# A change to a kernel

A Trainium2 kernel in raw Bass. Each change is traced through the code before it is run; then its result is given, and at the end why.

## The inputs

The reference program's inputs, by name, type and shape:

~~~text
L0_attn_a_x: float32 [16, 512, 128]
L0_attn_a_W_in: float32 [128, 512]
L0_attn_a_conv_w: float32 [4, 1, 256]
L0_attn_a_conv_b: float32 [256]
L0_attn_a_W_x: float32 [256, 96]
L0_attn_a_W_dt: float32 [64, 256]
L0_attn_a_b_dt: float32 [256]
L0_attn_a_A_log: float32 [256, 16]
L0_attn_a_D: float32 [256]
L0_attn_a_W_out: float32 [256, 128]
L0_attn_b_Wq: float32 [256, 128]
L0_attn_b_Wk: float32 [256, 128]
L0_attn_b_Wv: float32 [512, 128]
L0_attn_b_Wa: float32 [8, 128]
L0_attn_b_A_log: float32 [8]
L0_attn_b_dt_bias: float32 [8]
L0_attn_b_q_conv_w: float32 [256, 1, 4]
L0_attn_b_k_conv_w: float32 [256, 1, 4]
L0_attn_b_v_conv_w: float32 [512, 1, 4]
L0_attn_b_Wg: float32 [512, 128]
L0_attn_b_Wo: float32 [128, 512]
L0_attn_b_o_norm_w: float32 [64]
L0_ffn_gamma1: float32 [128]
L0_ffn_Wq: float32 [128, 128]
L0_ffn_bq: float32 [128]
L0_ffn_Wdown: float32 [128, 64]
L0_ffn_bdown: float32 [64]
L0_ffn_Wup: float32 [64, 256]
L0_ffn_bup: float32 [256]
L0_ffn_Wo: float32 [128, 128]
L0_ffn_bo: float32 [128]
L0_ffn_gamma2: float32 [128]
L0_ffn_Wg: float32 [128, 8]
L0_ffn_bg: float32 [8]
L0_ffn_We: float32 [8, 128, 128]
~~~

## The kernel

This version passes the check below. Parts that the changes do not touch are left out, as marked.

~~~python
import concourse.bass as bass
from concourse import mybir
from contextlib import ExitStack, contextmanager
F32 = mybir.dt.float32
BF16 = mybir.dt.bfloat16
ALU = mybir.AluOpType
ACT = mybir.ActivationFunctionType
AXX = mybir.AxisListType.X
P = 128
B = 16
T = 512
DM = 128
# ... lines 13 to 25 left out
RH = 8
RN = 32
RV = 64
# ... lines 29 to 60 left out
    def sb(name, shape, dt=F32):
        return ctx.enter_context(nc.sbuf_tensor(tag + name, shape, dt))
# ... lines 63 to 117 left out
def state_space(nc, x_in, x_out, w):
# ... lines 119 to 123 left out
    with layer_scope(nc) as ctx:
        sb, sem = alloc(nc, ctx)
# ... lines 126 to 161 left out
        hi_ready, rest_ready, mid_ready, upper_ready = sem("ss_hi_ready"), sem("ss_rest_ready"), sem("ss_mid_ready"), sem("ss_upper_ready")
# ... lines 163 to 201 left out
        def _(pool):
# ... lines 203 to 210 left out
            def body(post, mid, pre):
# ... lines 212 to 216 left out
                for n in range(ST):
                    if pre and n == 14:
                        pool.wait_ge(ln_ready, pre.count())
                        pool.tensor_tensor(dt[:, pre.slot, :, :], u[:, :, :], e[:, :, :], ALU.add).then_inc(dt_ready, 1)
# ... lines 221 to 232 left out
        def _(act):
# ... lines 234 to 248 left out
            def prepare(mid, pre, n):
# ... lines 250 to 270 left out
                if n == 11:
                    act.wait_ge(bc_ps, pre.count())
                    act.activation(bc_hi[:, :], ps[0:96, ODD, :], ACT.Copy).then_inc(hi_ready, 1)
                    act.wait_ge(hi_ready, pre.count())
                    act.activation(bc3[0:32, pre.slot, :], bc_hi[0:32, :], ACT.Copy)
                    act.wait_ge(rest_ready, pre.count())
                    act.activation(bc_mid[:, :], bc_r1[:, :], ACT.Copy).then_inc(mid_ready, 1)
# ... lines 278 to 307 left out
        def _(dve):
# ... lines 309 to 323 left out
            def scans(mid, n):
# ... lines 325 to 327 left out
                for k in range(n * CT, (n + 1) * CT):
# ... lines 329 to 331 left out
                    nc.vector.tensor_tensor_scan(state[:, k % RS, :], dA[:, k % RA, :], ps[:, DB + k % RB, :], 0.0,
                                                 ALU.mult, ALU.add).then_inc(scan_done, 1)
                    if k + RB < NK:
                        inflow(mid, k + RB)
            def finish(post, n):
                if n == 2:
                    dve.wait_ge(y_acc, post.count(NK))
                    for ct in range(CT):
                        last = nc.vector.scalar_tensor_tensor(out=y[:, ct, :], in0=h[:, post.slot, ct, :], scalar=d_skip[:, ct:ct + 1],
                                                              in1=ps[:, Y0 + ct, :], op0=ALU.mult, op1=ALU.add)
# ... lines 342 to 344 left out
                if n == 15:
# ... lines 346 to 348 left out
                    nc.vector.tensor_tensor(xn[:, :, :], xc[:, post.slot, :, :],
                                            ps[:, EVEN, :].rearrange("p (n d) -> p n d", n=NT), ALU.add).then_inc(xn_ready, 1)
            def statistics(pre):
# ... lines 352 to 356 left out
                nc.vector.tensor_scalar(var[:, :], mv[:, :, 1], LN_EPS, None, ALU.add).then_inc(var_ready, 1)
                link.end()
            def prepare(mid, pre, n):
                if n == 6:
                    for ct in range(CT):
                        dve.wait_ge(h_sig, pre.count(CT, ct + 1))
                        nc.vector.scalar_tensor_tensor(out=h[:, pre.slot, ct, :], in0=ps[:, EVEN + ct, :], scalar=conv_b[:, ct:ct + 1],
                                                       in1=sig[:, ct, :], op0=ALU.add, op1=ALU.mult).then_inc(h_ready, 1)
# ... lines 365 to 369 left out
                if n == 11:
                    dve.wait_ge(hi_ready, pre.count())
                    nc.vector.tensor_tensor(bc_r1[:, :], ps[0:96, ODD, :], bc_hi[:, :], ALU.subtract).then_inc(rest_ready, 1)
                if n == 12:
                    dve.wait_ge(mid_ready, pre.count())
# ... lines 375 to 484 left out
def feed_forward(nc, tag, x_in, x_out, w):
# ... lines 486 to 488 left out
    with layer_scope(nc) as ctx:
        sb, sem = alloc(nc, ctx, tag)
# ... lines 491 to 554 left out
        def _(pool):
# ... lines 556 to 575 left out
            def body(post, mid, pre):
# ... lines 577 to 591 left out
                if pre:
                    pool.wait_ge(z_ready, pre.count())
                    pool.tensor_tensor(zb[:, pre.slot, :, :], z[:, :, :], bc(bo[:, :].unsqueeze(1), P, NT, DM),
                                       ALU.add).then_inc(zb_ready, 1)
                if mid:
                    values(mid, 2)
                if post:
                    pool.wait_ge(xc_ready, post.count())
                    pool.wait_ge(xn_ready, post.count())
                    pool.tensor_tensor(xr[:, :, :], x1[:, :, :], xc[:, post.slot, :, :], ALU.add).then_inc(xr_ready, 1)
                if mid:
                    values(mid, 3)
                if post:
# ... lines 605 to 611 left out
                    pool.tensor_tensor(xn[:, :, :], xr[:, :, :], comb[:, :, :], ALU.add).then_inc(xn_ready, 1)
# ... lines 613 to 689 left out
        def _(dve):
# ... lines 691 to 698 left out
            def statistics(n, mid):
# ... lines 700 to 705 left out
                nc.vector.tensor_scalar(var[:, :], mv[:, :, 1], LN_EPS, None, ALU.add).then_inc(var_ready, 1)
            def normalised(n, mid):
# ... lines 708 to 713 left out
                nc.vector.tensor_scalar(ms[:, :], ms[:, :], RMS_EPS, None, ALU.add).then_inc(ms_ready, 1)
# ... lines 715 to 731 left out
            def weighted(n, tb):
                dve.wait_ge(p_ready, n.count(NT, tb + 1))
                mid_link(nc.vector.tensor_reduce(out=tot[:, tb, :], in_=s[:, tb, :, :], op=ALU.add, axis=AXX))
                mid_link(nc.vector.reciprocal(tot[:, tb, :], tot[:, tb, :]))
                dve.wait_ge(pv_ready, n.count(NT, tb + 1))
                nc.vector.tensor_reduce(out=attn[:, tb, :], in_=pv[:, tb % 2, :, :],
                                        op=ALU.add, axis=AXX).then_inc(o_done, 1)
# ... lines 739 to 745 left out
            def attended(n):
# ... lines 747 to 750 left out
                link(nc.vector.tensor_tensor(x1[:, :, :], ps[:, TURN, :].rearrange("p (n d) -> p n d", n=NT),
                                             zb[:, n.slot, :, :], ALU.add))
                norm_statistics(nc, link, x1, stats2, mv2)
                link(nc.vector.tensor_tensor(ms2[:, :], mv2[:, :, 0], mv2[:, :, 0], ALU.mult))
                link(nc.vector.tensor_tensor(ms2[:, :], ms2[:, :], mv2[:, :, 1], ALU.add))
                nc.vector.tensor_scalar(ms2[:, :], ms2[:, :], RMS_EPS, None, ALU.add).then_inc(ms2_ready, 1)
            def logits(n):
                dve.wait_ge(lg_ps, n.count())
                post_link(nc.vector.tensor_tensor(lg[:, :, :], ps[:, TURN, 0:NT * EX].rearrange("p (n e) -> p n e", n=NT),
                                                  bc(bg[:, :].unsqueeze(1), P, NT, EX), ALU.add))
# ... lines 761 to 763 left out
            def gates(n):
                dve.wait_ge(xn_ready, n.count())
                dve.wait_ge(eg_ready, n.count())
                post_link(nc.vector.tensor_reduce(out=gsum[:, :], in_=lg[:, :, :], op=ALU.add, axis=AXX))
                nc.vector.reciprocal(gsum[:, :], gsum[:, :]).then_inc(gates_ready, 1)
            def experts(n, tb):
                dve.wait_ge(mixed, n.count(2 * NT, 2 * tb + 2))
                nc.vector.tensor_reduce(out=comb[:, tb, :], in_=mix[:, tb % 2, :, :],
                                        op=ALU.add, axis=AXX).then_inc(summed, 1)
# ... lines 773 to 889 left out
def normalised_columns(nc, x_in, zt_d):
    with layer_scope(nc) as ctx:
        sb, sem = alloc(nc, ctx)
# ... lines 893 to 905 left out
            for a in range(2):
                sp.dma_start(xt[:, a, :, :], rows(x_in, a)).then_inc(x_loaded[a], 16)
            with sp.Fori(0, B // 2 - 1) as i:
                for a in range(2):
                    sp.wait_ge(z_ready, i * 2 + a + 1)
                    sp.dma_start(xt[:, a, :, :], rows(x_in, i * 2 + 2 + a)).then_inc(x_loaded[a], 16)
        @block.gpsimd
        def _(pool):
            link = Chain(pool, pool_step)
            link(pool.memset(ident[:, :], 0.0))
            diagonal(pool, link, ident[:, :], 0, [[-1, P]])
            link(pool.memset(zT[:, :, 0:PAD], 0.0))
            pool.memset(minus_half[:, :], -0.5).then_inc(consts_ready, 1)
            pool.wait_ge(consts_ready, 1)
            with pool.Fori(0, B) as i:
                pool.wait_ge(var_ready, i + 1)
                power(pool, rstd[:, :], var[:, :], minus_half[:, :]).then_inc(rstd_ready, 1)
        @block.vector
        def _(dve):
            link = Chain(dve, dve_step, 4)
            with dve.Fori(0, B // 2) as i:
                link.round(i)
                for a in range(2):
                    dve.wait_ge(x_loaded[a], i * 16 + 16)
                    norm_statistics(nc, link, xt[:, a, :, :], stats, mv)
                    nc.vector.tensor_scalar(var[:, :], mv[:, :, 1], LN_EPS, None, ALU.add).then_inc(var_ready, 1)
                    dve.wait_ge(rstd_ready, i * 2 + a + 1)
                    dve.wait_ge(zT_ps, i * 2 + a + 1)
                    normalise(nc, xt[:, a, :, :], z, mv, rstd).then_inc(z_ready, 1)
                link.end()
        @block.tensor
        def _(pe):
            pe.sem_inc(zT_ps, 1)
            pe.wait_ge(consts_ready, 1)
            with pe.Fori(0, B // 2) as i:
                for a in range(2):
                    pe.wait_ge(z_ready, i * 2 + a + 1)
                    pe.wait_ge(zT_ready, i * 2 + a + 1)
                    for tb in range(NT):
                        last = nc.tensor.transpose(ps[:, 0, tb * P:(tb + 1) * P], z[:, tb, :], ident[:, :])
                    last.then_inc(zT_ps, 1)
        @block.scalar
        def _(act):
            act.sem_inc(zT_ready, 1)
            for a in range(2):
                act.sem_inc(stored[a], 16)
            act.wait_ge(consts_ready, 1)
            with act.Fori(0, B // 2) as i:
                for a in range(2):
                    act.wait_ge(zT_ps, i * 2 + a + 2)
                    act.wait_ge(stored[a], i * 16 + 16)
                    act.activation(zT[:, a, PAD:PAD + T], ps[:, 0, :], ACT.Copy).then_inc(zT_ready, 1)
                    act.wait_ge(zT_ready, i * 2 + a + 2)
                    act.dma_start(zt_d[:, i * 2 + a, :], zT[:, a, :]).then_inc(stored[a], 16)
            for a in range(2):
                act.wait_ge(stored[a], B // 2 * 16 + 16)
def projections(nc, zt_d, k_d, q_d, d_d, v_d, w):
    NP = T // PCH
    assert NP == B
    KD, VD = RH * RN, RH * RV
    VT = P // B
    NV = PCH // VT
    REP = RN // J
    V0, D0, SS = 4, 6, 6
    with layer_scope(nc) as ctx:
        sb, sem = alloc(nc, ctx)
        wq, wk, wv = sb("pr_wq", [P, KD]), sb("pr_wk", [P, KD]), sb("pr_wv", [P, VD])
        cv, taps = sb("pr_cv", [P, TAPS, VD]), sb("pr_taps", [P, 2, HH, TAPS])
        u = sb("pr_u", [P, 2, 4, (PAD + PCH) * B])
        wa, wa_rep = sb("pr_wa", [P, RH]), sb("pr_wa_rep", [P, HH, J, RN])
        a_log, dt_b, a_exp = sb("pr_a_log", [P, HH]), sb("pr_dt_b", [P, HH]), sb("pr_a_exp", [P, HH])
        head_sum, spread = sb("pr_head_sum", [P, J, REP]), sb("pr_spread", [P, 4, J, RN])
        zb = sb("pr_zb", [P, B, PAD + PCH])
        zc = sb("pr_zc", [P, 2, (PAD + PCH) * B])
        sg = sb("pr_sg", [P, 4, 512])
        act_kq = sb("pr_act_kq", [P, 4, 512])
        sq = sb("pr_sq", [P, 4, 512])
        root, inv = sb("pr_root", [P, 512]), sb("pr_inv", [P, 512])
        kq = sb("pr_kq", [P, 2, 2, HH, B, TCH])
        du, de = sb("pr_du", [P, HH, 512]), sb("pr_de", [P, HH, 512])
        dec = sb("pr_dec", [P, 2, HH, B, TCH])
        vv, vs = sb("pr_vv", [P, NV, VD]), sb("pr_vs", [P, 2, VD])
        rest, parts = sb("pr_rest", [P, NV, VD]), sb("pr_parts", [P, PARTS, NV, VD], BF16)
        ps = ctx.enter_context(nc.psum_tensor("pr_ps", [P, 8, 512], F32))
        weights_in, pool_step, consts_ready, a_ready, taps_ready = sem("pr_weights_in"), sem("pr_pool_step"), sem("pr_consts_ready"), sem("pr_a_ready"), sem("pr_taps_ready")
        dve_step, root_ready = sem("pr_dve_step"), sem("pr_root_ready")
        z_in, z_ready = sem("pr_z_in"), sem("pr_z_ready")
        u_ps, u_ready, last_tap, conv_done = sem("pr_u_ps"), sem("pr_u_ready"), sem("pr_last_tap"), sem("pr_conv_done")
        kq_sig, kq_silu, kq_sq, ss_ps, inv_ready, inv_ps, kq_ready = sem("pr_kq_sig"), sem("pr_kq_silu"), sem("pr_kq_sq"), sem("pr_ss_ps"), sem("pr_inv_ready"), sem("pr_inv_ps"), sem("pr_kq_ready")
        d_ps, d_read, du_ready, de_ready, ln_ready, dl_ready, d_ready = sem("pr_d_ps"), sem("pr_d_read"), sem("pr_du_ready"), sem("pr_de_ready"), sem("pr_ln_ready"), sem("pr_dl_ready"), sem("pr_d_ready")
        v_ps, v_sig, v_ready = sem("pr_v_ps"), sem("pr_v_sig"), sem("pr_v_ready")
        hi_ready, rest_ready, mid_ready, lo_ready = sem("pr_hi_ready"), sem("pr_rest_ready"), sem("pr_mid_ready"), sem("pr_lo_ready")
        d_stored, kq_stored, v_stored = sem("pr_d_stored"), sem("pr_kq_stored"), sem("pr_v_stored")
        block = ctx.enter_context(nc.Block())
        NW = 5 + 2 * HH + 2 * J
        CONV = 4 * (TAPS - 1)
        def tapped(n, tap):
            return n // 2 * (CONV // 2) + tap * 2 + n % 2 + 1
        @block.sync
        def _(sp):
            for dst, src in ((wq[:, :], w["Wq"]), (wk[:, :], w["Wk"]), (wv[:, :], w["Wv"]), (wa[:, :], w["Wa"])):
                sp.dma_start(dst, src).then_inc(weights_in, 16)
            sp.dma_start(cv[:, :, :], bc(w["v_conv_w"].unsqueeze(0), P, TAPS, VD)).then_inc(weights_in, 16)
            for a, src in enumerate((w["q_conv_w"], w["k_conv_w"])):
                for h in range(HH):
                    sp.dma_start(taps[:, a, h, :], src[:, h * P:(h + 1) * P].rearrange("t p -> p t"),
                                 allow_slow_non_contiguous=True).then_inc(weights_in, 16)
            for j in range(J):
                sp.dma_start(a_log[RN * j:RN * (j + 1), :], bc(w["A_log"][j:j + 1, :], RN, HH)).then_inc(weights_in, 16)
                sp.dma_start(dt_b[RN * j:RN * (j + 1), :], bc(w["dt_bias"][j:j + 1, :], RN, HH)).then_inc(weights_in, 16)
            def body(post, mid, pre):
                if mid:
                    sp.wait_ge(d_ready, mid.count())
                    for c in range(2):
                        sp.dma_start(d_d[mid.index() * 2 + c], dec[:, c, :, :, :].rearrange("p h b t -> p (h b t)")).then_inc(d_stored, 16)
                    sp.wait_ge(kq_ready, mid.count(4))
                    for c in range(2):
                        for a, dst in enumerate((q_d, k_d)):
                            sp.dma_start(dst[mid.index() * 2 + c], kq[:, a, c, :, :, :].rearrange("p h b t -> p (h b t)")).then_inc(kq_stored, 16)
                    sp.wait_ge(lo_ready, mid.count(NV))
                    for part in range(PARTS):
                        for m in range(NV):
                            for h in range(HH):
                                sp.dma_start(v_d[part * HH + h, bass.ds(mid.index() * PCH + m * VT, VT)].rearrange("t (b j) v -> (t b) (j v)", j=J),
                                             parts[:, part, m, h * J * RV:(h + 1) * J * RV]).then_inc(v_stored, 16)
            pipelined(sp, body)
            sp.wait_ge(v_stored, NP * PARTS * NV * HH * 16)
            sp.wait_ge(kq_stored, NP * 4 * 16)
            sp.wait_ge(d_stored, NP * 2 * 16)
            for dst in (k_d, q_d, d_d):
                sp.dma_start(dst[2 * NP:2 * NP + 3], dst[0:3]).then_inc(d_stored, 16)
            sp.dma_start(v_d[:, T:T + PCH], v_d[:, 0:PCH]).then_inc(v_stored, 16)
            sp.wait_ge(d_stored, (NP * 2 + 3) * 16)
            sp.wait_ge(v_stored, (NP * PARTS * NV * HH + 1) * 16)
        @block.gpsimd
        def _(pool):
            link = Chain(pool, pool_step)
            link(pool.memset(head_sum[:, :, :], 1.0))
            link(pool.affine_select(out=head_sum[:, :, :], in_=head_sum[:, :, :], compare_op=ALU.is_ge, fill=0.0, base=0,
                                    pattern=[[-RN, J], [0, REP]], channel_multiplier=1))
            link(pool.affine_select(out=head_sum[:, :, :], in_=head_sum[:, :, :], compare_op=ALU.is_ge, fill=0.0, base=RN - 1,
                                    pattern=[[RN, J], [0, REP]], channel_multiplier=-1))
            link(pool.memset(spread[:, :, :, :], 0.0))
            for n in range(4):
                diagonal(pool, link, spread[:, n, :, :], -RN * n, [[-REP, J], [0, RN]])
            pool.memset(u[:, 0, :, 0:PAD * B], 0.0)
            pool.drain().then_inc(consts_ready, 1)
            def body(post, mid, pre):
                if mid:
                    if post:
# ... lines 1056 to 1066 stand in the diff
        @block.scalar
        def _(act):
            act.wait_ge(weights_in, NW * 16)
            act.activation(a_exp[:, :], a_log[:, :], ACT.Exp).then_inc(a_ready, 1)
            def value_sigmoid(n, m):
                act.wait_ge(v_ps, n.count(NV, m + 1))
                if m >= 2:
                    act.wait_ge(v_ready, n.count(NV, m - 1))
                act.activation(vs[:, m % 2, :], ps[:, V0 + m % 2, :], ACT.Sigmoid).then_inc(v_sig, 1)
            def body(post, mid, pre):
                if pre:
                    if mid:
                        act.wait_ge(z_ready, mid.count())
                    act.dma_start(zb[:, :, :], zt_d[:, :, bass.ds(pre.index() * PCH, PAD + PCH)]).then_inc(z_in, 16)
                if mid:
                    value_sigmoid(mid, 0)
                    for n in range(4):
                        act.wait_ge(conv_done, mid.count(CONV, tapped(n, TAPS - 2)))
                        act.activation(sg[:, n, :], ps[:, n, :], ACT.Sigmoid).then_inc(kq_sig, 1)
                    for n in range(4):
                        act.wait_ge(kq_silu, mid.count(4, n + 1))
                        act.activation(sq[:, n, :], act_kq[:, n, :], ACT.Square).then_inc(kq_sq, 1)
                    value_sigmoid(mid, 1)
                if pre:
                    act.wait_ge(z_in, pre.count(16))
                    act.activation(zc[:, pre.slot, :].rearrange("p (t b) -> p b t", b=B), zb[:, :, :], ACT.Copy).then_inc(z_ready, 1)
                if mid:
                    act.wait_ge(ss_ps, mid.count())
                    act.activation(root[:, :], ps[:, SS, :], ACT.Sqrt).then_inc(root_ready, 1)
                    act.wait_ge(du_ready, mid.count())
                    act.activation(de[:, :, :], de[:, :, :], ACT.Exp, scale=-1.0).then_inc(de_ready, 1)
                    act.wait_ge(de_ready, mid.count())
                    act.activation(de[:, :, :], de[:, :, :], ACT.Ln, bias=1.0).then_inc(ln_ready, 1)
                if mid:
                    act.wait_ge(dl_ready, mid.count())
                    if post:
                        act.wait_ge(d_stored, post.count(2 * 16))
                    for h in range(HH):
                        last = act.activation(dec[:, :, h, :, :].rearrange("p c b t -> p c t b"),
                                              du[:, h, :].rearrange("p (c t b) -> p c t b", b=B, c=2), ACT.Exp,
                                              scale=-1.0)
                    last.then_inc(d_ready, 1)
                if pre:
                    if post:
                        act.wait_ge(conv_done, post.count(CONV))
                    if mid:
                        act.activation(u[:, pre.slot, :, 0:PAD * B], u[:, mid.slot, :, PCH * B:(PAD + PCH) * B], ACT.Copy)
                    act.wait_ge(u_ps, pre.count())
                    for pair in range(2):
                        for n in (2 * pair, 2 * pair + 1):
                            act.activation(u[:, pre.slot, n, PAD * B:(PAD + PCH) * B], ps[:, n, :], ACT.Copy).then_inc(u_ready, 1)
                        for n in (2 * pair, 2 * pair + 1):
                            act.wait_ge(u_ready, pre.count(4, n + 1))
                            act.activation(ps[:, n, :], ps[:, n, :], ACT.Copy,
                                           scale=taps[:, n // HH, n % HH, TAPS - 1:TAPS]).then_inc(last_tap, 1)
                if mid:
                    value_sigmoid(mid, 2)
                    value_sigmoid(mid, 3)
            pipelined(act, body)
        @block.vector
        def _(dve):
            dve.wait_ge(weights_in, NW * 16)
            dve.wait_ge(consts_ready, 1)
            nc.vector.tensor_tensor(cv[:, :, :], cv[:, :, :], bc(wv[:, :].unsqueeze(1), P, TAPS, VD), ALU.mult)
            nc.vector.tensor_copy(wa_rep[:, :, :, :], bc(wa[:, :].rearrange("p (h j) -> p h j", h=HH).unsqueeze(3), P, HH, J, RN)).then_inc(taps_ready, 1)
            dve.wait_ge(a_ready, 1)
            link = Chain(dve, dve_step, 3)
            def values(n, m, before):
                if before:
                    dve.wait_ge(rest_ready, before.count(NV, m + 1))
                dve.wait_ge(v_sig, n.count(NV, m + 1))
                nc.vector.tensor_tensor(vv[:, m, :], vs[:, m % 2, :], ps[:, V0 + m % 2, :], ALU.mult).then_inc(v_ready, 1)
            def apply_taps(pre, pair):
                for tap in range(TAPS - 1):
                    for n in (2 * pair, 2 * pair + 1):
                        if tap == 0:
                            dve.wait_ge(last_tap, pre.count(4, n + 1))
                        else:
                            dve.wait_ge(conv_done, pre.count(CONV, tapped(n, tap - 1)))
                        nc.vector.scalar_tensor_tensor(out=ps[:, n, :], in0=u[:, pre.slot, n, tap * B:(tap + PCH) * B],
                                                       scalar=taps[:, n // HH, n % HH, tap:tap + 1], in1=ps[:, n, :],
                                                       op0=ALU.mult, op1=ALU.add).then_inc(conv_done, 1)
            def body(post, mid, pre):
                if mid:
# ... lines 1151 to 1157 left out
                    nc.vector.tensor_scalar(du[:, 0, :], ps[:, D0, :], dt_b[:, 0:1], None, ALU.add).then_inc(d_read, 1)
                    link(nc.vector.tensor_scalar(du[:, 1, :], ps[:, D0 + 1, :], dt_b[:, 1:2], None, ALU.add))
# ... lines 1160 to 1164 left out
                    link(nc.vector.tensor_scalar(inv[:, :], root[:, :], 1e-6, None, ALU.add))
                    nc.vector.reciprocal(inv[:, :], inv[:, :]).then_inc(inv_ready, 1)
                    dve.wait_ge(ln_ready, mid.count())
                    link(nc.vector.scalar_tensor_tensor(out=du[:, :, :], in0=du[:, :, :], scalar=0.0, in1=de[:, :, :],
                                                        op0=ALU.max, op1=ALU.add))
# ... lines 1170 to 1239 left out
def recurrence(nc, k_d, q_d, d_d, v_d, sq_d):
# ... lines 1241 to 1250 left out
    with layer_scope(nc) as ctx:
        sb, sem = alloc(nc, ctx)
# ... lines 1253 to 1357 left out
        def _(dve):
# ... lines 1359 to 1363 left out
            link(nc.vector.tensor_reduce(out=own[:, :], in_=own8[:, :, :, :].rearrange("p x a m -> p m (x a)"), op=ALU.add, axis=AXX))
            link(nc.vector.tensor_reduce(out=key_rows[:, :], in_=own[:, :], op=ALU.add, axis=AXX))
            nc.vector.tensor_scalar(key_rows[:, :], key_rows[:, :], -0.5, 0.5, ALU.mult, ALU.add).then_inc(masks_ready, 1)
# ... lines 1367 to 1375 left out
            def add(i, s, h, p):
# ... lines 1377 to 1380 left out
                nc.vector.tensor_tensor(arg[:, h, c0:c1].rearrange("p (b w) -> p b w", b=n),
                                        faded[:, h, c0:c1].rearrange("p (b w) -> p b w", b=n),
                                        ps[:, b0:b0 + n, 0:XW], ALU.add).then_inc(arg_ready, 1)
            own_part(0, 0, 0)
            with dve.Fori(0, T // SR // ROUNDS) as turns:
                for i in (turns * ROUNDS + u for u in range(ROUNDS)):
                    for s in range(SR):
                        add(i, s, 0, 0)
                        own_part(i, s, 1)
                        add(i, s, 0, 1)
                        add(i, s, 1, 0)
                        own_part(i, s + 1, 0)
                        add(i, s, 1, 1)
# ... lines 1394 to 1506 left out
def outputs(nc, x_in, x_out, zt_d, sq_d, w):
    VD = RH * RV
    NVT = VD // P
    OT, WO = 4, 6
    with layer_scope(nc) as ctx:
        sb, sem = alloc(nc, ctx)
        ident, minus_half = sb("po_ident", [P, P]), sb("po_minus_half", [P, NT, RH])
        wg, wo, onorm = sb("po_wg", [P, VD]), sb("po_wo", [P, NVT, DM]), sb("po_onorm", [P, 1])
        xt, xn, zT = sb("po_xt", [P, NT, DM]), sb("po_xn", [P, NT, DM]), sb("po_zT", [P, 2, T])
        s, e, o2 = sb("po_s", [P, 2, NT, VD]), sb("po_e", [P, NT, VD]), sb("po_o2", [P, NT, VD])
        o, eg, y = sb("po_o", [P, 2, NT, VD]), sb("po_eg", [P, NT, VD]), sb("po_y", [P, 2, NT, VD])
        ssum, rms = sb("po_ssum", [P, NT, RH]), sb("po_rms", [P, NT, RH])
        oT = sb("po_oT", [P, 2, VD])
# ... lines 1520 to 1596 left out
        def _(dve):
# ... lines 1598 to 1601 left out
            def body(post, mid, pre):
# ... lines 1603 to 1612 left out
                if mid:
                    dve.wait_ge(o2_ready, mid.count())
                    link(nc.vector.tensor_reduce(out=ssum[:, :, :], in_=o2[:, :, :].rearrange("p n (h v) -> p n h v", v=RV),
                                                 op=ALU.add, axis=AXX))
                    nc.vector.tensor_scalar(ssum[:, :, :], ssum[:, :, :], 1.0 / RV, 1e-5, ALU.mult, ALU.add).then_inc(ss_ready, 1)
# ... lines 1618 to 1620 left out
                if post:
# ... lines 1622 to 1624 left out
                    nc.vector.tensor_tensor(xn[:, :, :], ps[:, WO + post.slot, :].rearrange("p (n d) -> p n d", n=NT), xt[:, :, :],
                                            ALU.add).then_inc(xn_ready, 1)
# ... lines 1627 to 1709 left out
~~~

## The check

Each version is built for the chip and then run in the instruction-level simulator with its race detector on. The run must end, and the outputs must be finite and agree with the reference within bounds. A version can fail by a data race, a semaphore race, a deadlock, NaN or inf, wrong values, a read of memory that it has not written, or a refusal by the build. The simulator fills memory that was never written with NaN and refuses most reads of bytes that still belong to an earlier tile.

## Change 1, to the kernel above

~~~diff
--- before.py
+++ after.py
@@ -1056,11 +1056,11 @@
                         pool.wait_ge(v_stored, post.count(PARTS * NV * HH * 16))
                     for m in range(NV):
                         pool.wait_ge(v_ready, mid.count(NV, m + 1))
-                        pool.tensor_copy(parts[:, 0, m, :], vv[:, m, :]).then_inc(hi_ready, 1)
+                        pool.tensor_tensor(parts[:, 0, m, :], vv[:, m, :], vv[:, m, :], ALU.max).then_inc(hi_ready, 1)
                         pool.wait_ge(hi_ready, mid.count(NV, m + 1))
                         pool.tensor_tensor(rest[:, m, :], vv[:, m, :], parts[:, 0, m, :], ALU.subtract).then_inc(rest_ready, 1)
                         pool.wait_ge(rest_ready, mid.count(NV, m + 1))
-                        pool.tensor_copy(parts[:, 1, m, :], rest[:, m, :]).then_inc(mid_ready, 1)
+                        pool.tensor_tensor(parts[:, 1, m, :], rest[:, m, :], rest[:, m, :], ALU.max).then_inc(mid_ready, 1)
                         pool.wait_ge(mid_ready, mid.count(NV, m + 1))
                         pool.tensor_tensor(parts[:, 2, m, :], rest[:, m, :], parts[:, 1, m, :], ALU.subtract).then_inc(lo_ready, 1)
             pipelined(pool, body)
~~~

### Trace

1. The diff has two hunks' worth of edits, both in the Pool body of `projections`.
   - First: `pool.tensor_copy(parts[:, 0, m, :], vv[:, m, :])` becomes a `tensor_tensor` with `vv[:, m, :]` twice and `ALU.max`. It still writes `parts` part 0 and increments `hi_ready`.
   - Second: `pool.tensor_copy(parts[:, 1, m, :], rest[:, m, :])` becomes the same form over `rest[:, m, :]`. It still writes `parts` part 1 and increments `mid_ready`.
   - No semaphore, wait, slot, allocation or PSUM bank changes.

2. Shapes. `NP = T // PCH` with `assert NP == B` gives PCH = 512/16 = 32. VT = 128/16 = 8, so NV = 4. VD = 8*64 = 512. `vv` and `rest` are [128, 4, 512] F32, and `parts` is BF16 with PARTS leading. Every operand of both new instructions is [128, 512], with unit step and start partition 0. For m = 3 the slice `vv[:, 3, :]` covers elements 1536 to 2047 of 2048, so it stays inside the tensor. All three operands of each instruction agree in shape.

3. Engine and memory. Is any operand in PSUM, which GpSimd cannot touch? `vv`, `rest` and `parts` all come from `sb(...)`, so they are SBUF. The PSUM product is formed on VectorE in `values`. Closed.

4. Is `max` with a bf16 output legal on Pool? The output cast already occurs in a `tensor_tensor`: `pool.tensor_tensor(parts[:, 2, m, :], rest[:, m, :], parts[:, 1, m, :], ALU.subtract)` takes F32 and BF16 inputs and writes BF16. The new form has two F32 inputs, which is less mixed. The Trainium skill's GPSIMD engine-selection table names elementwise add/mul/max on a tile as GPSIMD work that is merely about 2× slower than VectorE. That treats max as a speed question and lists no prohibition, though it does not list opcodes the builder accepts. It is not an accumulation, so no low-precision reduction arises. A small doubt about the builder remains.

5. Value. For finite x, max(x, x) = x in fp32, and the write then rounds to BF16. Could the high part differ from the copy's rounding? Both convert an fp32 value on output. Even a different last bit would be absorbed: `rest` is computed from the stored `parts[:, 0, m, :]`, and part 2 from the stored part 1. The three parts still sum to `vv` to the same order. A signed zero is harmless. Exact wrapping integer behaviour concerns only 32-bit integer dtypes, not these. Closed.

6. Ordering by hand, first trip, m = 0. DVE's `values` increments `v_ready`, and Pool waits `mid.count(NV, 1)`, which is 1. The max reads `vv[:, 0, :]`, writes part 0, and `hi_ready` becomes 1. Pool waits 1, subtracts into `rest`, and `rest_ready` becomes 1. After that wait the second max reads `rest`, and `mid_ready` becomes 1 and is waited before the last subtract. At m = 3 the thresholds are 4. On a middle trip, say trip 8 counted from 1, they run from 29 to 32, and on trip 16 from 61 to 64. One increment per m is kept in every case.

7. Can the second read of `vv` race with DVE's next write? DVE waits `rest_ready` at `before.count(NV, m + 1)` before writing `vv[:, m, :]`. That increment follows Pool's wait on `hi_ready`, carried by the max itself, so both source reads have completed. In the next trip, `parts` is rewritten after `v_stored` at `post.count(PARTS * NV * HH * 16)`. The new part-0 write stands behind that same wait, and SP's stores wait on `lo_ready`.

8. Does the second read of `rest` add a hazard? Its writer is the Pool subtract just waited on through `rest_ready`. The next write to the same `rest[:, m, :]` comes a trip later on Pool, after `mid_ready` was waited. Closed.

9. Port contention. A two-input GpSimd instruction time-multiplexes its read port and can block a VectorE instruction that has two SBUF inputs. The lock only delays, and every consumer waits on a semaphore. The cross-quadrant hang concerns VectorE instructions, and all starts here are partition 0. This lengthens time only.

10. Weighing. No race, count or value fault was found. The riskiest new access is the doubled read of `vv[:, m, :]`, closed by `dve.wait_ge(rest_ready, before.count(NV, m + 1))`. The remaining risk is a builder refusal of `max` on Pool, which nothing printed supports. The forecast is that the version passes, somewhat slower.

Verdict before the run: it passes the check (chance of passing: 93 in 100).

### Result

The version was refused by the build.

~~~text
AssertionError: tensor_tensor on nc.gpsimd: max with in0 dt.float32, in1 dt.float32 and out dt.bfloat16 has no Pool-engine datapath: with a floating-point out the Pool engine runs only pow, or add, subtract and mult on floating-point inputs (neuron-cc: NCC_IBIR766 "the Pool engine only supports pow/add/subtract/mult for float TensorTensor", or NCC_IXCG966 / NCC_IXCG083 when in0 is a 32- or 64-bit integer); use nc.vector.tensor_tensor
  line 1040, in projections: @block.gpsimd
  line 1066, in _: pipelined(pool, body)
  line 95, in pipelined: body(None, first, first.near(1))
  line 1059, in body: pool.tensor_tensor(parts[:, 0, m, :], vv[:, m, :], vv[:, m, :], ALU.max).then_inc(hi_ready, 1)
~~~

## Trying a fix

The message says that the Pool engine has no datapath for `max` with float32 `in0` and `in1` and a bfloat16 `out`; with a floating-point output it runs only pow, or add, subtract and mult on floating-point inputs. Line 1059, which change 1 rewrote, asks for `ALU.max` over `vv[:, m, :]` twice into the BF16 `parts`. The build stops there, while `body` is traced for its second call in `pipelined`. The second rewritten line, over `rest[:, m, :]` into part 1, has the same dtypes and operation and would be refused next. A repair that keeps `tensor_tensor` on Pool needs a two-input operation that is supported and returns its input. Multiplying by a tile of 1.0 does so exactly before the BF16 write and keeps engine, operands and semaphores; moving to VectorE would change the ordering.

~~~diff
--- before.py
+++ after.py
@@ -987,4 +987,5 @@
         vv, vs = sb("pr_vv", [P, NV, VD]), sb("pr_vs", [P, 2, VD])
         rest, parts = sb("pr_rest", [P, NV, VD]), sb("pr_parts", [P, PARTS, NV, VD], BF16)
+        ones = sb("pr_ones", [P, VD])
         ps = ctx.enter_context(nc.psum_tensor("pr_ps", [P, 8, 512], F32))
         weights_in, pool_step, consts_ready, a_ready, taps_ready = sem("pr_weights_in"), sem("pr_pool_step"), sem("pr_consts_ready"), sem("pr_a_ready"), sem("pr_taps_ready")
@@ -1049,4 +1050,5 @@
             for n in range(4):
                 diagonal(pool, link, spread[:, n, :, :], -RN * n, [[-REP, J], [0, RN]])
+            link(pool.memset(ones[:, :], 1.0))
             pool.memset(u[:, 0, :, 0:PAD * B], 0.0)
             pool.drain().then_inc(consts_ready, 1)
@@ -1057,9 +1059,9 @@
                     for m in range(NV):
                         pool.wait_ge(v_ready, mid.count(NV, m + 1))
-                        pool.tensor_tensor(parts[:, 0, m, :], vv[:, m, :], vv[:, m, :], ALU.max).then_inc(hi_ready, 1)
+                        pool.tensor_tensor(parts[:, 0, m, :], vv[:, m, :], ones[:, :], ALU.mult).then_inc(hi_ready, 1)
                         pool.wait_ge(hi_ready, mid.count(NV, m + 1))
                         pool.tensor_tensor(rest[:, m, :], vv[:, m, :], parts[:, 0, m, :], ALU.subtract).then_inc(rest_ready, 1)
                         pool.wait_ge(rest_ready, mid.count(NV, m + 1))
-                        pool.tensor_tensor(parts[:, 1, m, :], rest[:, m, :], rest[:, m, :], ALU.max).then_inc(mid_ready, 1)
+                        pool.tensor_tensor(parts[:, 1, m, :], rest[:, m, :], ones[:, :], ALU.mult).then_inc(mid_ready, 1)
                         pool.wait_ge(mid_ready, mid.count(NV, m + 1))
                         pool.tensor_tensor(parts[:, 2, m, :], rest[:, m, :], parts[:, 1, m, :], ALU.subtract).then_inc(lo_ready, 1)
~~~

Mult on two float32 inputs is in the message's permitted list, and x times 1.0 is x. The new tile takes 2 KiB per partition, which should fit beside roughly 125 KiB in this layer. Its memset goes through `link`, which likely increments and waits on `pool_step`, so the later reads are ordered. Every per-trip count stays as it was. The small remaining risk is the left-out body of `Chain` or another build rule. Chance of passing: 93 in 100.

The patched version passed the check.

The run confirms that the build accepts `ALU.mult` on both lines and that the values agree; nothing was run on a chip. The patch cures the fault for the check and gives up `max`, the second read of the source and 2 KiB per partition for `ones`. "keeps engine, operands" is false: `in1` is now `ones[:, :]`. "second call", the space total and `link`'s wait rested on left-out lines.

## Why change 1 failed

Pool `tensor_tensor` is legal by operation together with dtypes, and the build's own message gives the rule. Before the change, `pool.tensor_copy` made the same F32 to BF16 conversion without an ALU operation, so the rule did not touch these lines. The kept Pool line that writes part 2 in BF16 uses `ALU.subtract`, which is on the allowed list.

On a chip. The build refuses this version, so no program exists and nothing reaches a chip.

The trace in hindsight. Step 4 went wrong. It argued that the form "is less mixed" than the existing subtract, and it took the skill's table row for elementwise add/mul/max as a speed question only. The neighbour it compared used `ALU.subtract`, so it supported the casts but not `max`. The row recommends VectorE and does not say that Pool accepts every operation it names.

Every Pool `tensor_tensor` printed in the passing kernel uses `ALU.add` or `ALU.subtract`, while `ALU.max` appears on VectorE. That should have kept the opcode doubt open. Step 10 named the right remaining risk but dismissed it, and 93 was too high with that doubt unresolved.

The counts in steps 2 and 6 recount correctly, with NV = 4 and thresholds 29 to 32 and 61 to 64. Step 7 holds for the wait chain, which the patched version keeps.

To carry over. When a `tensor_tensor` is put on Pool, or its operation or dtypes are changed there, check the ALU operation itself against what Pool runs for those input and output dtypes: with a floating-point output, only pow, or add, subtract and mult on floating-point inputs. A neighbour with the same dtypes but another operation does not show it legal.
